# A change to a kernel

A Trainium2 kernel in raw Bass. Each change is traced through the code before it is run; then its result is given, and at the end why.

## The inputs

From the reference program:

~~~python
kernel_name = 'mk_flamingo_gated_d1_seqx_r4_f1fa02'
~~~

The reference program's inputs, by name, type and shape:

~~~text
x: float32 [4, 512, 512]
ctx_2048: float32 [4, 512, 512]
g_xattn: float32 [1]
g_ffn: float32 [1]
L0_xattn_ln_w: float32 [512]
L0_xattn_ln_b: float32 [512]
L0_xattn_wq: float32 [2048, 512]
L0_xattn_wq_scale: float32 []
L0_xattn_q_in_scale: float32 [512]
L0_xattn_wqx: float32 [2048, 512]
L0_xattn_wqx_scale: float32 []
L0_xattn_qx_in_scale: float32 [512]
L0_xattn_wk: float32 [1024, 512]
L0_xattn_wk_scale: float32 []
L0_xattn_k_in_scale: float32 [512]
L0_xattn_wv: float32 [1024, 512]
L0_xattn_wv_scale: float32 []
L0_xattn_v_in_scale: float32 [512]
L0_xattn_w_kv_x: float32 [2048, 512]
L0_xattn_qln_w: float32 [128]
L0_xattn_qln_b: float32 [128]
L0_xattn_kln_w: float32 [128]
L0_xattn_kln_b: float32 [128]
L0_xattn_qxln_w: float32 [128]
L0_xattn_qxln_b: float32 [128]
L0_xattn_kxln_w: float32 [128]
L0_xattn_kxln_b: float32 [128]
L0_xattn_wproj: float32 [512, 4096]
L0_xattn_proj_w_scale: float32 []
L0_xattn_proj_in_scale: float32 []
L0_xattn_proj_smooth: float32 [4096]
L0_ffn_w_gate_up: float32 [4096, 512]
L0_ffn_w_down: float32 [512, 2048]
~~~

## The kernel

This version passes the check below. Parts that the changes do not touch are left out, as marked.

~~~python
from contextlib import ExitStack
import concourse.bass as bass
from concourse import mybir
ALU = mybir.AluOpType
ACT = mybir.ActivationFunctionType
AX = mybir.AxisListType.X
F32 = mybir.dt.float32
F16 = mybir.dt.float16
BF16 = mybir.dt.bfloat16
U16 = mybir.dt.uint16
RMAX = bass.bass_isa.ReduceOp.max
EPS = 1e-5
MAGIC = 12582912.0
NB, S, DM, D, NG = 4, 512, 512, 128, 8
NT = NB * 4
NIT = NB * NG
SLOTS = 16
NSLOT = NIT * SLOTS
# ... lines 19 to 24 left out
FIRST, PAST = -28, NSLOT + 20
PVLAG = 9
PVS = ((0,), (1,), (2, 3), ())
GEMM_AT = 7
TILES = ((0, 0), (0, 1), (1, 0), (1, 1), (2, 0), (2, 1), (3, 0), (3, 1))
# ... lines 30 to 39 stand in the diff
SCALE_AT = {"sum": 303, "whole": 308, "fac": 310}
FLAG_AT = {"sum": 306, "whole": 324, "fac": 326}
# ... lines 42 to 60 left out
def tiles_at(n, step=0):
    it, j = divmod(n - GEMM_AT + 2 * SLOTS, SLOTS)
    return [(it, *TILES[j // 2])] if j % 2 == step and 0 <= it < NIT else []
def heads_at(n):
    out = []
    for o in range(6):
        it, j = divmod(n - HEADS_AT[o] + SLOTS, SLOTS)
        if j == 0 and 0 <= it < NIT:
# ... lines 69 to 75 stand in the diff
        it, j = divmod(n - after - TILE_LOAD[t] + 2 * SLOTS, SLOTS)
        if j == 0 and 0 < it < NG:
            out.append((it, t))
    return out
def prep_at(n, what):
    return [(it, t) for it, t in tiles_of(n, PREP[what]) if t < 4]
# ... lines 82 to 84 left out
    it, j = divmod(n - KV_AT[what] + 2 * SLOTS, SLOTS)
    return [it] if j == 0 and 0 < it < NG else []
def x_steps(n, what):
    b, at = divmod(n, NG * SLOTS)
# ... lines 89 to 91 left out
def out_at(n):
    hc, t = divmod(n - PVLAG, 4)
    return [hc] if 0 <= hc < NHC and t == 2 else []
def pairs_at(n, when):
    pair, j = divmod(n - when, 8)
    return [pair] if j == 0 and 0 <= pair < NHC // 2 else []
def stored(pairs, i):
    return 16 * ((pairs - i + 2) // 3)
SUMS = [("sum", "wgu", j, j) for j in range(32)] + [("sum", "wd", j, 32 + j) for j in range(16)]
SPLITS = [("split", "wp", j, j) for j in range(32)]
JOBS = [t for i in range(16) for t in SUMS[3 * i:3 * i + 3] + SPLITS[2 * i:2 * i + 2]]
# ... lines 103 to 105 left out
LAST_SPLIT = max(m for m, job in enumerate(JOBS) if job[0] == "split")
LAST_SUM = max(m for m, job in enumerate(JOBS) if job[0] == "sum")
def job_slots():
    scale = JOBS.index(("scale", None, 0, 0))
    at = {JOBS_FROM + m * 8 // 3: m for m in range(scale)}
# ... lines 111 to 114 left out
def job_tables():
    value, before = {}, {}
# ... lines 117 to 123 left out
    for m, (what, _, _, _) in enumerate(JOBS):
        i = (K0 + m) % 2
        before[m] = (store.get(i), summed.get(i))
# ... lines 127 to 135 left out
        elif what == "split":
            for name in ("l_hi", "l_lo", f"l_st{i}", "l_ab"):
                up(name, m)
# ... lines 139 to 144 stand in the diff
        now = [("AB"[half], it * 4 + tt) for it, tt, half in tiles_at(n)]
        now += [("T", it * 6 + o) for it, o in heads_at(n)]
        now += [("X", 4 * b + kt) for b, kt in x_steps(n, "turn")]
        now += [("W", it) for it in kv_at(n, "whole")] + [("C", b) for b, _ in x_steps(n, "cxw")]
        now += [("S", 0)] * (n == SCALE_AT["whole"]) + [("F", 0)] * (n == FLAG_AT["whole"])
        order += [(n, use) for use in now]
    bank, older = {}, {}
    last = {k: ("X0", 0) for k in range(4)}
    turn = [5, 6, 7, 0, 1, 2, 3]
    for n, use in order:
# ... lines 155 to 158 left out
        bank[use] = k
        if k in last:
            older[use] = last[k]
        last[k] = use
    return bank, older, [last[k] for k in range(4)]
BANK, OLDER, RAMP_LAST = ring_tables()
# ... lines 165 to 172 left out
    def wait_ge(self, sem, value):
        if value > self.passed.get(sem, 0):
            self.passed[sem] = value
            self.e.wait_ge(self.sems[sem], value)
    def done(self, instruction):
        self.links += 1
        instruction.then_inc(self.sems[self.name], 1)
        self.e.wait_ge(self.sems[self.name], self.links)
SEMS = (
    "const x_ld ctx_ld w_ld0 w_ld1 raw_ld0 raw_ld1 raw_ld2 w_st0 w_st1 cat_st0 cat_st1 cat_st2 l_st0 l_st1 "
# ... lines 183 to 190 stand in the diff
).split()
def flamingo(nc, x, ctx, w4, wkv, lnp, insc, hln, smooth, scal, wp, wgu, wd, ident, out):
    ws = nc.dram_tensor("ws", (NG, 128, 8192), F16, kind="Internal").ap()
    catd = nc.dram_tensor("catd", (NB, 128, 32, S), F16, kind="Internal").ap()
    wpld = nc.dram_tensor("wpld", (128, 32, 512), F16, kind="Internal").ap()
    wgt = nc.dram_tensor("wgt", (128, 32, 512), BF16, kind="Internal").ap()
    wdt = nc.dram_tensor("wdt", (128, 16, 512), BF16, kind="Internal").ap()
    with ExitStack() as top:
        psum = top.enter_context(nc.psum_tensor("psum", [128, 8, 512], F32))
        def sbt(stack, name, shape, dt):
            return stack.enter_context(nc.sbuf_tensor(name, shape, dt))
# ... lines 202 to 206 left out
        ratio = c("ratio", [128, 4, 6])
# ... lines 208 to 214 left out
        wmean, magic = c("wmean", [128, 3, 5]), c("magic", [128, 1])
# ... lines 216 to 223 left out
        raw = [c(f"raw{i}", [128, 768]) for i in range(3)]
# ... lines 225 to 232 left out
        xh = [a(f"xh{i}", [128, 4, 6, 128]) for i in range(2)]
        ast, bst = [a(f"ast{i}", [128, 2, 6]) for i in range(2)], [a(f"bst{i}", [128, 6]) for i in range(2)]
        ars, brs = [a(f"ars{i}", [128, 2, 4]) for i in range(2)], [a(f"brs{i}", [128, 2, 2]) for i in range(2)]
        y32 = [a(f"y32_{i}", [128, 512]) for i in range(2)]
        qk = [a(f"qk{i}", [128, 6, 2, 512], F16) for i in range(2)]
        first = qk[1][:, 0, 0, :].bitcast(F32)
# ... lines 239 to 248 left out
        cy = [a(f"cy{i}", [128, 1024], BF16) for i in range(3)]
# ... lines 250 to 267 left out
        wgs = xqt[:].rearrange("p a b c -> p (a b c)").rearrange("p (k n) -> p k n", k=4)
        cat = [wbt[:, i, :].rearrange("p (k n) -> p k n", k=32) for i in range(2)]
        xr2 = [raw[i][:, 0:512] for i in range(2)]
        late_src = {"wgu": wgu, "wd": wd, "wp": wp}
        SB = lambda n: psum[:, n % 4, :]
        OB = psum[:, 4, :]
        PJ = psum[:, 0, :]
        TR = psum[:, 1, :].bitcast(BF16)
        DN = psum[:, 2, :]
# ... lines 277 to 280 left out
        XBANK = lambda b, kt: psum[:, BANK["X", 4 * b + kt], :] if b > 0 else psum[:, kt, :]
        def out_place(hc):
            it, s = divmod(hc, 4)
            b, g = divmod(it, NG)
            return it, s, b, s // 2 * 16 + g * 2 + s % 2
        def pt_part(n):
# ... lines 287 to 294 stand in the diff
                                ("cat_st2", stored(NHC // 2, 2))):
                q.wait_ge(name, value)
        def weights_over(q):
            q.wait_ge("gb", NIT * 4)
            q.wait_ge("cx_lo", NB * 4)
            q.wait_ge("l_ab", JV["l_ab", LAST_SPLIT])
            for m in (len(JOBS) - 2, len(JOBS) - 1):
                q.wait_ge(f"l_st{(K0 + m) % 2}", JV[f"l_st{(K0 + m) % 2}", m])
        def sp_program(handle):
# ... lines 304 to 308 left out
            def load_ctx(b):
                q.wait_ge("x_tr", 4 * b + 4)
                e.dma_start(xt[:], ctx[b]).then_inc(s["ctx_ld"], 16)
            def load_raw(it, t):
                k = place_of(it, t)
                q.wait_ge("w_dn", k - 2)
                src = wkv[it][:, (t - 4) * 512:(t - 3) * 512] if t >= 4 else w4[it][:, t * 768:(t + 1) * 768]
                e.dma_start(raw[k % 3][:, 0:src.shape[1]], src).then_inc(s[f"raw_ld{k % 3}"], 16)
            def store_w(it, k):
                cols = slice(k * 1024, (k + 1) * 1024)
                q.wait_ge("w_dn", it * 6 + 6)
                e.dma_start(ws[it][:, cols], wbt[:, it % 2, cols]).then_inc(s[f"w_st{it % 2}"], 16)
            def load_w(it, k):
                cols = slice(k * 1024, (k + 1) * 1024)
# ... lines 323 to 344 left out
            def store_job(m):
                what, src, j, _ = JOBS[m]
                i = (K0 + m) % 2
                if what == "tern":
                    q.wait_ge("l_t2", JV["l_t2", m])
                    dst = wgt if src == "wgu" else wdt
                    e.dma_start(dst[:, j, :], raw[i][:, 512:768].bitcast(BF16)).then_inc(s[f"l_st{i}"], 16)
                elif what == "split":
                    q.wait_ge("l_lo", JV["l_lo", m])
                    e.dma_start(wpld[:, j], raw[i][:, 512:768].bitcast(F16)).then_inc(s[f"l_st{i}"], 16)
            def load_cat(u):
                b, h = divmod(u, 2)
                if u >= 2:
                    q.wait_ge("pj", 2 * (u - 2) + 2)
# ... lines 359 to 385 stand in the diff
                nw, j = divmod(n + 8 + 2 * SLOTS, SLOTS)
                if j < 8 and NG <= nw < NIT:
                    load_w(nw, j)
                for pair in pairs_at(n, OUT_AT["store"]):
                    _, _, b, ft = out_place(2 * pair)
                    q.wait_ge("o_q", 2 * pair + 2)
                    e.dma_start(catd[b][:, ft:ft + 2, :], cy[pair % 3][:].bitcast(F16).rearrange(
                        "p (f t) -> p f t", f=2)).then_inc(s[f"cat_st{pair % 3}"], 16)
                for it, t in tiles_of(n, 0):
# ... lines 395 to 401 stand in the diff
                for b, _ in x_steps(n, "ctx"):
                    load_ctx(b)
# ... lines 404 to 406 left out
                m = JOB_AT.get(n - 3, -1)
                if m >= 0:
# ... lines 409 to 426 stand in the diff
            for T in range(NT + 2):
                if 0 < T < NT and T % 2 == 1 and T // 2 + 2 < NT // 2:
                    load_cat(T // 2 + 2)
                if T + 2 < NT:
                    load_x2(T + 2)
# ... lines 432 to 437 left out
        def pe_program(handle):
            q = Queue(handle, "pe_own", s)
            e = q.e
            def read(kind, i):
                if kind == "A":
# ... lines 443 to 449 stand in the diff
                    q.wait_ge("xy", 16)
                elif kind == "X":
                    q.wait_ge("xy", 4 * i + 4)
                elif kind == "W":
                    q.wait_ge("wxf", i + 1)
                elif kind == "C":
                    q.wait_ge("cxf", i + 1)
# ... lines 457 to 459 left out
                if use in OLDER:
                    read(*OLDER[use])
# ... lines 462 to 474 stand in the diff
                free_bank(("S", 0))
                q.wait_ge("l_r", 1)
                e.matmul(psum[:, BANK["S", 0], 0:2], ones[:], wsc[:, 0:2], start=True, stop=True).then_inc(s["l_ar"], 1)
# ... lines 478 to 482 left out
            def x_turn(b, kt):
                bank = XBANK(b, kt)
# ... lines 485 to 487 left out
                for t in range(4):
                    q.wait_ge("x_n", 4 * b + t + 1)
                    ins = e.transpose(bank[:, t * 128:(t + 1) * 128], xt[:, t, kt * 128:(kt + 1) * 128], idf[:])
                ins.then_inc(s["x_tr"], 1)
            def gemm(it, tt, part):
                b, i, n = it // NG, it % 2, it * 4 + tt
                xv = xq[b % 2][:].bitcast(F16)
                if part == 0:
# ... lines 496 to 502 stand in the diff
                    free_bank(("B", n))
                if part < 3 and tt == 0:
                    q.wait_ge("x_q", xq_value(b, (0, 1, 3)[part]))
                if part == 3 and tt == 0:
                    q.wait_ge("cx_lo", 4 * b + 4)
                    if b == 0:
                        q.wait_ge("w_dn", it * 6 + 6)
                bank = psum[:, BANK["A" if part < 2 else "B", n], :]
                ts = slice(tt * 128, (tt + 1) * 128)
                if part < 3:
                    for v, o0, c0, c1 in ([(0, 0, 0, 256)], [(1, 256, 256, 512)],
                                          [(2, 0, 512, 640), (3, 128, 640, 768)])[part]:
                        for kt in range(4):
                            for h in range(2):
                                ins = e.matmul(bank[:, o0:o0 + c1 - c0], xv[:, v, kt * 512 + tt * 128:kt * 512 + (tt + 1) * 128],
                                               wb[i][:, h, kt, c0:c1], start=kt == 0 and h == 0, stop=kt == 3 and h == 1)
                        if v == 1:
                            ins.then_inc(s["ga"], 1)
                else:
                    for kt in range(4):
                        for k, (u, w) in enumerate(((0, 0), (0, 1), (1, 0))):
                            ins = e.matmul(bank[:, 256:512], ctxh[:, u, kt, ts], wkvb[i][:, w, kt, :],
                                           start=kt == 0 and k == 0, stop=kt == 3 and k == 2)
                    ins.then_inc(s["gb"], 1)
            def head(it, o):
# ... lines 528 to 534 stand in the diff
            def scores(n):
                it, sl_ = divmod(n, SLOTS)
                att, h, st = sl_ // 8, sl_ // 4 % 2, sl_ % 4
                i, jq, jk = it % 2, att * 2 + h, 4 + att
                q.wait_ge("hd_lo", it * 6 + max(HEAD_ORDER.index(jq), HEAD_ORDER.index(jk)) + 1)
                q.wait_ge("lo", n - 3)
# ... lines 541 to 543 left out
                for k, (u, w) in enumerate(((0, 0), (0, 1), (1, 0))):
                    ins = e.matmul(SB(n), qk[i][:, jq, u, ss], qk[i][:, jk, w, :], start=k == 0, stop=k == 2)
                ins.then_inc(s["scores"], 1)
            def pv(hc, t):
                it, att = hc // 4, hc % 4 // 2
                if t == 0:
                    for k in range(4):
                        q.wait_ge(f"tr{k}", 16 * (hc + 1))
                    q.wait_ge("vx_lo", it * 4 + 4)
                    q.wait_ge("o_y", hc)
                src, v = pt[hc % 2], vv[it % 3]
                for k, (u, w) in enumerate(((0, 0), (0, 1), (1, 0))):
                    ins = e.matmul(OB, v[:, t, u, att, :], src[:, w, t, :], start=t == 0 and k == 0, stop=t == 3 and k == 2)
                if t == 3:
                    ins.then_inc(s["pv"], 1)
            flag_value = []
            def project(T, k0, k1):
# ... lines 561 to 567 stand in the diff
                        q.wait_ge("flag", 1)
                        flag_value.append(e.value_load(flag[0:1, 0:1], min_val=0, max_val=1))
# ... lines 570 to 578 left out
            def turn_h1(T):
# ... lines 580 to 582 left out
                for kt in range(4):
                    ins = e.transpose(TR[:, kt * 128:(kt + 1) * 128], h1b[:, kt * 128:(kt + 1) * 128], idb[:])
                ins.then_inc(s["h1_tr"], 1)
            def gate_up(T, k):
# ... lines 587 to 593 stand in the diff
                        ins = e.matmul(dst, h1t[T % 2][:, kt, :], wgs[:, kt, c0:c0 + 512], start=kt == 0, stop=kt == 3)
                ins.then_inc(s["gu"], 1)
            def turn_h2(T, half_):
# ... lines 597 to 599 left out
                for k in range(8):
                    c0 = half_ * 1024 + k * 128
                    ins = e.transpose(TR2[:, k * 128:(k + 1) * 128], hq[:, c0:c0 + 128], idb[:])
                ins.then_inc(s["h2_tr"], 1)
            def down(T):
# ... lines 605 to 607 left out
                for k in range(16):
                    ins = e.matmul(DN, hqt[T % 2][:, k, :], wds[:, k, :], start=k == 0, stop=k == 15)
# ... lines 610 to 617 stand in the diff
                hc, t = divmod(n - PVLAG, 4)
                if 0 <= hc < NHC:
                    for u in PVS[t]:
                        pv(hc, u)
                for step in range(2):
                    for it, tt, half in tiles_at(n, step):
# ... lines 624 to 630 left out
                for b, _ in x_steps(n, "cxw"):
# ... lines 632 to 640 left out
            for T in range(NT + 2):
# ... lines 642 to 657 left out
                if T == 0:
                    q.wait_ge("o_y", NHC)
# ... lines 660 to 666 stand in the diff
                if 0 < T < NT:
                    turn_h1(T)
        def dve_program(handle):
            q = Queue(handle, "dve_own", s)
            e = q.e
            def factor(bank, whole, fac, kind, n):
# ... lines 673 to 687 left out
            def head_sums(it, t):
                k = place_of(it, t)
                r, h = raw[k % 3], 2 if t >= 4 else 5
                src = r[:, 0:512].rearrange("p (k n) -> p k n", k=2)[:, :, 0:128] if t >= 4 else \
                    r[:, 0:640].rearrange("p (k n) -> p k n", k=5)
                q.wait_ge(f"raw_ld{k % 3}", JV[f"raw_ld{k % 3}", k])
                q.wait_ge("wc", k - 2)
                return e.tensor_reduce(wmean[:, k % 3, 0:h], src, AX, ALU.add)
# ... lines 696 to 703 stand in the diff
                                       apply_absolute_value=True)
                if t == 5:
                    q.done(last)
                    e.tensor_tensor(wmx[:, it, 0:1], wmx[:, it, 2:3], wmx[:, it, 3:4], ALU.max).then_inc(s["wxp"], 1)
            def kv_factor(it):
                k = place_of(it, 4) % 3
                factor(WBANK(it), wmx[:, it, 1:2], wfa[:, it:it + 1], "wx", it)
                q.wait_ge("wxf", it + 1)
                q.wait_ge("wx_pt", 2 * it + 2)
                e.tensor_scalar(wmean[:, k:k + 2, 0:2], wmean[:, k:k + 2, 0:2], -1.0 / D, wfa[:, it:it + 1],
                                ALU.mult, ALU.mult).then_inc(s["wm"], 2)
# ... lines 715 to 730 left out
            def x_quant(b, k):
                part, step = divmod(k, 5)
# ... lines 733 to 754 left out
            def v_lo(it, tt):
                n, ix = it * 4 + tt, it % 3
                bank = psum[:, BANK["B", n], :]
                q.wait_ge("vh", n + 1)
                e.scalar_tensor_tensor(vv[ix][:, tt, 1], bank.rearrange("p (a b) -> p a b", a=2)[:, :, 128:256], VSCALE,
                                       vv[ix][:, tt, 0], ALU.mult, ALU.subtract).then_inc(s["vx_lo"], 1)
            def stats_a(it, tt):
# ... lines 762 to 764 left out
                bank = psum[:, BANK["A", n], :].rearrange("p (a h i) -> p a i h", a=2, h=2)
                e.bn_stats(ast[n % 2][:, 0, :], bank[:, 0])
                e.bn_stats(ast[n % 2][:, 1, :], bank[:, 1]).then_inc(s["a_st"], 1)
            def stats_b(it, tt):
# ... lines 769 to 771 left out
                bank = psum[:, BANK["B", n], :].rearrange("p (h i) -> p i h", h=2)
# ... lines 773 to 780 left out
            def norm_b(it, tt):
                n = it * 4 + tt
                q.wait_ge("vh", n + 1)
                q.wait_ge("b_rs", n + 1)
                q.wait_ge("hd_tr", (it - 1) * 6)
                e.tensor_tensor(xh[it % 2][:, tt, 4:6, :],
                                psum[:, BANK["B", n], :].rearrange("p (h i) -> p h i", h=2)[:, :, 0:128],
                                brs[n % 2][:, 1, :].unsqueeze(2).broadcast_to([128, 2, 128]),
                                ALU.mult).then_inc(s["b_n"], 1)
            def row_max(n):
                q.wait_ge("scores", n + 1)
                q.wait_ge("exp", n - 7)
                e.tensor_reduce(nmx[:, n % 8:n % 8 + 1], SB(n), AX, ALU.max, negate=True).then_inc(s["mx"], 1)
            def recip(n):
                k = slice(n % 8, n % 8 + 1)
                q.wait_ge("exp", n + 1)
                e.reciprocal(psm[:, k], psm[:, k]).then_inc(s["rc"], 1)
            def lo(n):
                k = n % 4
                q.wait_ge("hi", n + 1)
                e.scalar_tensor_tensor(pp[k][:, 1, :], SB(n), prs[:, n % 8:n % 8 + 1], pp[k][:, 0, :],
# ... lines 802 to 815 stand in the diff
                ins.then_inc(s["o_w"], 1)
            def job(m):
                what, src, j, _ = JOBS[m]
                i = (K0 + m) % 2
                f, o = raw[i][:, 0:512], raw[i][:, 512:768]
                if what in ("sum", "scale"):
                    return
                stored, summed = JB[m]
                if what == "tern":
                    ob = o.bitcast(BF16)[:, 0:512]
                    q.wait_ge("l_t1", JV["l_t1", m])
                    q.wait_ge(f"l_st{i}", JV[f"l_st{i}", stored])
# ... lines 828 to 843 left out
                    q.done(e.tensor_scalar(wsc[:, k:k + 1], psum[:, BANK["S", 0], k - 4:k - 3], 1.0 / size, EPS, ALU.mult, ALU.max))
# ... lines 845 to 918 left out
            for v in range(4):
                e.tensor_tensor(ysc[:, v, :], rins[:, v, :], lnp_s[:, 0:4], ALU.mult)
                ins = e.tensor_tensor(ybi[:, v, :], rins[:, v, :], lnp_s[:, 4:8], ALU.mult)
# ... lines 922 to 929 left out
            for h, v in enumerate(RATIO_OF):
                e.tensor_scalar(ratio[:, :, h], insc_s[:, v, :], cm[:, v:v + 1], (1.0, 1.0, 1.0, 8.0)[v], ALU.mult, ALU.mult)
# ... lines 932 to 934 left out
            q.wait_ge("pre_a", 1)
            e.tensor_tensor(cproj[:], cproj[:], tg[:, 0:1], ALU.mult)
# ... lines 937 to 949 stand in the diff
            q.wait_ge("pre_f", 1)
            q.done(e.tensor_scalar(hf[:], hf[:], float(D) ** -0.25, None, ALU.mult))
# ... lines 952 to 974 stand in the diff
                    if half == 0:
                        stats_a(it, tt)
                    else:
                        stats_b(it, tt)
            for n in range(FIRST, PAST):
                if 0 <= n - 1 < NSLOT:
                    recip(n - 1)
                if 0 <= n < NSLOT:
                    row_max(n)
                if 0 <= n - 2 < NSLOT:
# ... lines 985 to 991 stand in the diff
                    head_means(it, kt)
                for it, t in kv_prep_at(n, "part"):
                    kv_part(it, t)
                for it in kv_at(n, "fac"):
                    kv_factor(it)
# ... lines 997 to 1006 left out
                for b, _ in x_steps(n, "cxf"):
# ... lines 1008 to 1029 left out
        def act_program(handle):
            q = Queue(handle, "act_own", s)
            e = q.e
            def x_turned(b, kt, v):
                q.wait_ge("x_tr", 4 * b + kt + 1)
                q.wait_ge("const_ready", 1)
                if b >= 2 and kt == 0:
# ... lines 1037 to 1053 stand in the diff
                q.wait_ge("gb", (it - 1) * 4)
                q.wait_ge(f"w_st{i}", 128 * (it // 2))
                e.activation(wb[i][:, 0, kt, :], raw[k % 3][:], ACT.Copy).then_inc(s["w_hi"], 1)
            def kv_mid(it, t):
                k = place_of(it, t)
                q.wait_ge("wm", k + 1)
                r = raw[k % 3][:, 0:512].rearrange("p (k n) -> p k n", k=2)
                for kt in range(2):
                    e.activation(r[:, kt, 0:128], r[:, kt, 0:128], ACT.Identity, bias=wmean[:, k % 3, kt:kt + 1],
                                 scale=wfa[:, it:it + 1])
                e.activation(r[:, :, 128:256], r[:, :, 128:256], ACT.Copy, scale=wfa[:, it:it + 1]).then_inc(s["wc"], 1)
            def kv_hi(it, t):
                k, i = place_of(it, t), it % 2
                q.wait_ge("wc", k + 1)
                q.wait_ge("gb", (it - 1) * 4)
                q.wait_ge(f"w_st{i}", 128 * (it // 2))
                e.activation(wkvb[i][:, 0, 2 * t - 8:2 * t - 6], raw[k % 3][:, 0:512].rearrange("p (k n) -> p k n", k=2),
                             ACT.Copy).then_inc(s["w_hi"], 1)
            def ctx_mid(b, kt):
                q.wait_ge("cxf", b + 1)
                e.activation(xt[:, kt, :], xt[:, kt, :], ACT.Copy, scale=cfa[:, b:b + 1]).then_inc(s["cx_md"], 1)
            def ctx_hi(b, kt):
                q.wait_ge("cx_md", 4 * b + kt + 1)
                q.wait_ge("gb", b * NG * 4)
                e.activation(ctxh[:, 0, kt, :], xt[:, kt, :], ACT.Copy).then_inc(s["cx_hi"], 1)
            def v_hi(it, tt):
                n, ix = it * 4 + tt, it % 3
                bank = psum[:, BANK["B", n], :]
                q.wait_ge("b_st", n + 1)
# ... lines 1083 to 1088 stand in the diff
                q.wait_ge("hd_tr", n + 1)
                q.wait_ge("hd_lo", n - 1)
                e.activation(y32[n % 2][:], psum[:, BANK["T", n], :], ACT.Identity, bias=hb[:, vec:vec + 1],
                             scale=hw[:, vec:vec + 1]).then_inc(s["y32"], 1)
            def exps(n):
                k = slice(n % 8, n % 8 + 1)
                q.wait_ge("mx", n + 1)
                q.wait_ge("sc", n - 7)
                e.activation(SB(n), SB(n), ACT.Exp, bias=nmx[:, k], accum_out=psm[:, k]).then_inc(s["exp"], 1)
            def scale(n):
# ... lines 1099 to 1102 left out
            def hi(n):
# ... lines 1104 to 1106 left out
            def o_out(hc):
# ... lines 1108 to 1112 left out
                e.activation(cy[hc // 2 % 3][:, hc % 2 * 512:(hc % 2 + 1) * 512], OB, ACT.Copy,
                             scale=f).then_inc(s["o_y"], 1)
            def job(m):
# ... lines 1116 to 1118 left out
                if what == "sum":
                    q.wait_ge(f"raw_ld{i}", JV[f"raw_ld{i}", K0 + m])
                    e.activation(f, f, ACT.Abs, accum_out=wsum[:, col:col + 1]).then_inc(s["l_sum"], 1)
                elif what == "tern":
                    k = 6 if src == "wgu" else 7
                    q.wait_ge(f"raw_ld{i}", JV[f"raw_ld{i}", K0 + m])
                    q.wait_ge("l_sc", 1)
                    e.activation(f, f, ACT.Identity, bias=magic[:], scale=wsc[:, k:k + 1]).then_inc(s["l_t1"], 1)
                elif what == "split":
                    q.wait_ge("l_lo", JV["l_lo", m])
                    e.activation(f, o.bitcast(F16)[:, 0:512], ACT.Abs, accum_out=lsum[:, j:j + 1]).then_inc(s["l_ab"], 1)
# ... lines 1130 to 1156 stand in the diff
                    scale(n - 1)
                if 0 <= n < NSLOT:
                    exps(n)
                if 0 <= n - 1 < NSLOT:
# ... lines 1161 to 1166 stand in the diff
                for it, o in heads_at(n):
                    head_y(it, o)
                for b, kt in x_steps(n, "turn"):
                    x_turned(b, kt, 0)
                    x_turned(b, kt, 1)
# ... lines 1172 to 1181 stand in the diff
                    kv_mid(it, t)
                for it, t in kv_prep_at(n, "hi"):
                    kv_hi(it, t)
# ... lines 1185 to 1221 left out
        def pool_program(handle):
            q = Queue(handle, "pool_own", s)
            e = q.e
# ... lines 1225 to 1237 stand in the diff
                f = kfac[it % 4]
                q.wait_ge("cxf", b + 1)
                q.wait_ge("wxf", g + 1)
                q.wait_ge("o_y", (it - 3) * 4)
                e.tensor_scalar(f[:, 0:1], cmx[:, b, 1:2], wmx[:, g, 1:2], 2.0 ** -20, ALU.mult, ALU.mult)
                q.done(e.tensor_scalar(f[:, 1:2], cfa[:, b:b + 1], wfa[:, g:g + 1], 1.0, ALU.mult, ALU.mult))
                e.tensor_scalar(eps6[it % 4][:, 5:6], f[:, 1:2], f[:, 1:2], EPS * D, ALU.mult, ALU.mult)
                e.tensor_scalar(f[:, 2:4], aco[:, 16 + 2 * g:18 + 2 * g], f[:, 0:1], 8.0,
                                ALU.mult, ALU.mult).then_inc(s["gf"], 1)
# ... lines 1247 to 1249 left out
            def w_lo(it, kt):
                k, i = place_of(it, kt), it % 2
                q.wait_ge("w_hi", k + 1)
                e.tensor_tensor(wb[i][:, 1, kt, :], raw[k % 3][:], wb[i][:, 0, kt, :], ALU.subtract).then_inc(s["w_dn"], 1)
            def kv_lo(it, t):
                k, i, h = place_of(it, t), it % 2, slice(2 * t - 8, 2 * t - 6)
                q.wait_ge("w_hi", k + 1)
                e.tensor_tensor(wkvb[i][:, 1, h], raw[k % 3][:, 0:512].rearrange("p (k n) -> p k n", k=2),
                                wkvb[i][:, 0, h], ALU.subtract).then_inc(s["w_dn"], 1)
# ... lines 1259 to 1271 left out
            def rstd_a(it, tt):
                n = it * 4 + tt
                rs = ars[n % 2]
                q.wait_ge("a_st", n + 1)
                q.wait_ge("a_n", n - 1)
                q.wait_ge("gf", it + 1)
                q.done(e.tensor_tensor(rs[:, 0, :].rearrange("p (a h) -> p a h", h=2),
                                       ast[n % 2][:].rearrange("p a (h k) -> p a h k", k=3)[:, :, :, 2],
                                       eps6[it % 4][:, 0:4].rearrange("p (a h) -> p a h", h=2), ALU.add))
                e.tensor_tensor(rs[:, 1, :], rs[:, 0, :], mhalf[:, 0:4], ALU.pow).then_inc(s["a_rs"], 1)
            def rstd_b(it, tt):
# ... lines 1283 to 1289 stand in the diff
                e.tensor_tensor(rs[:, 1, :], rs[:, 0, :], mhalf[:, 0:2], ALU.pow).then_inc(s["b_rs"], 1)
            def head_hi(it, o):
                j, n = HEAD_ORDER[o], it * 6 + o
                q.wait_ge("y32", n + 1)
                q.wait_ge("scores", (it - 1) * SLOTS)
                e.tensor_scalar(qk[it % 2][:, j, 0, :], y32[n % 2][:], 1.0, 1.0, ALU.mult,
                                ALU.mult).then_inc(s["hd_hi"], 1)
            def head_lo(it, o):
                j, n = HEAD_ORDER[o], it * 6 + o
# ... lines 1299 to 1308 stand in the diff
                i = (K0 + m) % 2
                if what == "split":
                    q.wait_ge(f"raw_ld{i}", JV[f"raw_ld{i}", K0 + m])
                    e.tensor_scalar(wps[:, j, :], raw[i][:, 0:512], 1.0, 1.0, ALU.mult, ALU.mult).then_inc(s["l_hi"], 1)
            q.wait_ge("pre_v", 1)
            q.done(e.partition_all_reduce(rcm[:], cm[:], 128, RMAX))
            e.partition_all_reduce(hm[:], ha[:], 128, RMAX).then_inc(s["pre_p"], 1)
# ... lines 1316 to 1331 stand in the diff
                    if half == 0:
                        rstd_a(it, tt)
                    else:
                        rstd_b(it, tt)
# ... lines 1336 to 1341 stand in the diff
                for it in kv_at(n, "spread"):
                    w_spread(it)
                for it, kt in prep_at(n, "lo"):
                    w_lo(it, kt)
                for it, t in kv_prep_at(n, "lo"):
# ... lines 1347 to 1410 left out
~~~

## The check

Each version is built for the chip and then run in the instruction-level simulator with its race detector on. The run must end, and the outputs must be finite and agree with the reference within bounds. A version can fail by a data race, a semaphore race, a deadlock, NaN or inf, wrong values, a read of memory that it has not written, or a refusal by the build. The simulator fills memory that was never written with NaN and refuses most reads of bytes that still belong to an earlier tile.

## Change 1, to the kernel above

~~~diff
--- before.py
+++ after.py
@@ -30,10 +30,12 @@
 HEADS_AT = (9, 12, 14, 16, 18, 22)
 FACTORS_AT = 7
 TILE_LOAD = (-8, -4, -3, -1, -13, -12)
-PREP = {"mean": 2, "near": 3, "far": 4, "hi": 5, "lo": 6}
+PREP = {"mean": 2, "rest": 3, "hi": 4, "lo": 5}
 KV_AT = {"spread": -10, "whole": -9, "fac": -8}
 KV_PREP = {"part": 2, "mid": 6, "hi": 7, "lo": 8}
 STORE_W = 8
+ACT_NORM = 9 * 4
+WG_AT, CAT_AT, X2_AT = (444, 488), (472, 496), 506
 RAMP = -4
 OUT_AT = {"clip": 17, "field": 18, "step": 19, "add": 20, "sub": (21, 23), "store": 26}
 JOBS_FROM, TERN_FROM = 92, 309
@@ -69,7 +71,7 @@
             out.append((it, o))
     return out
 def place_of(it, t):
-    return it * 6 + (t if it == 0 else (t + 2) % 6)
+    return it * 6 + ((0, 3, 4, 5, 1, 2)[t] if it == 0 else (t + 2) % 6)
 def tiles_of(n, after):
     out = []
     for t in (4, 5, 0, 1, 2, 3):
@@ -139,6 +141,9 @@
             store[i] = summed[i] = m
     return value, before
 JV, JB = job_tables()
+def wait_b_n(q, tiles):
+    q.wait_ge("b_n", min(tiles, ACT_NORM))
+    q.wait_ge("b_na", tiles - ACT_NORM)
 def ring_tables():
     order = []
     for n in range(FIRST, PAST):
@@ -183,8 +188,8 @@
     "wg_ld wd_ld wpl_ld cat_ld0 cat_ld1 x2_ld0 x2_ld1 o_st0 o_st1 "
     "pre_v pre_p pre_a pre_h pre_r pre_f pre_w const_ready x_mv x_rs x_n x_tr xy x_w x_q "
     "cx_pt cxp cxs cxw cxf cx_md cx_hi cx_lo wxp wxs wxw wxf wx_pt wm wc w_hi w_dn gf "
-    "ga gb vh vx_lo a_st b_st a_rs b_rs a_n b_n hd_tr y32 hd_hi hd_lo "
-    "scores mx exp rc sc hi lo tr0 tr1 tr2 tr3 pv o_y o_w o_q "
+    "ga gb vh vx_lo a_st b_st a_rs b_rs a_n b_n b_na hd_tr y32 hd_hi hd_lo "
+    "scores mx exp rc sc hi lo tr0 tr1 tr2 tr3 pv o_y o_c o_w o_q "
     "l_sum l_r l_ar l_sc l_t1 l_t2 l_hi l_lo l_ab l_fr l_fa flag "
     "id_b pj x1 f_mv f_rs h1b h1_tr h1t gu sl hh hx h2m hq m3 h2_tr hqt dn fin "
     "pe_own dve_own act_own pool_own sp_own"
@@ -287,8 +292,9 @@
             return pt[n // 4 % 2][:].rearrange("p u t s -> p (u t) s")[:, :, n % 4 * 128:(n % 4 + 1) * 128]
         s = {name: top.enter_context(nc.semaphore("s_" + name)) for name in SEMS}
         def attention_over(q):
+            wait_b_n(q, NIT * 4)
             for name, value in (("pv", NHC), ("o_q", NHC), ("lo", NSLOT), ("hi", NSLOT), ("exp", NSLOT),
-                                ("vx_lo", NIT * 4), ("hd_lo", NIT * 6), ("a_n", NIT * 4), ("b_n", NIT * 4),
+                                ("vx_lo", NIT * 4), ("hd_lo", NIT * 6), ("a_n", NIT * 4),
                                 ("x_q", xq_value(NB - 1, 3)),
                                 ("tr0", NSLOT * 4), ("tr1", NSLOT * 4), ("tr2", NSLOT * 4), ("tr3", NSLOT * 4),
                                 ("cat_st0", stored(NHC // 2, 0)), ("cat_st1", stored(NHC // 2, 1)),
@@ -359,27 +365,33 @@
                 for i in range(3):
                     q.wait_ge(f"cat_st{i}", stored((b + 1) * NG * 2, i))
                 e.dma_start(cat[u % 2][:], catd[b][:, :, h * 256:(h + 1) * 256]).then_inc(s[f"cat_ld{u % 2}"], 16)
+            def load_cat_part(u, k):
+                q.wait_ge("gb", (NIT - 1 + u) * 4)
+                for i in range(3):
+                    q.wait_ge(f"cat_st{i}", stored(NG * 2, i))
+                e.dma_start(cat[u][:, 4 * k:4 * k + 4, :], catd[0][:, 4 * k:4 * k + 4, u * 256:(u + 1) * 256]).then_inc(
+                    s[f"cat_ld{u}"], 16)
             def load_x2(T):
                 q.wait_ge("x1", T - 1)
                 e.dma_start(xr2[T % 2], x[T * 128:(T + 1) * 128, :]).then_inc(s[f"x2_ld{T % 2}"], 16)
-            def load_wg(i):
-                q.wait_ge("gb", (NIT - NG * (1 - i)) * 4)
+            def load_wg(c):
+                q.wait_ge("gb", (NIT - NG * (c < 8)) * 4)
                 for m in (len(JOBS) - 2, len(JOBS) - 1):
                     q.wait_ge(f"l_st{(K0 + m) % 2}", JV[f"l_st{(K0 + m) % 2}", m])
-                e.dma_start(wgs[:, 2 * i:2 * i + 2, :], wgt[:, 16 * i:16 * i + 16, :].rearrange(
-                    "p (k c) n -> p k (c n)", k=2)).then_inc(s["wg_ld"], 16)
+                e.dma_start(wgs[:, c // 4, c % 4 * 1024:(c % 4 + 1) * 1024].rearrange("p (c n) -> p c n", c=2),
+                            wgt[:, 2 * c:2 * c + 2, :]).then_inc(s["wg_ld"], 16)
             for dst, src in ((idf[:], ident), (lnp_s[:], lnp), (insc_s[:], insc), (hln_s[:], hln),
                              (smo_s[:], smooth), (scal_s[:], scal)):
                 e.dma_start(dst, src).then_inc(s["const"], 16)
             load_x(0)
-            for t in range(4):
-                load_raw(0, t)
-            load_ctx(0)
+            load_raw(0, 0)
             load_raw(0, 4)
             load_raw(0, 5)
+            load_raw(0, 1)
+            load_ctx(0)
+            load_raw(0, 2)
+            load_raw(0, 3)
             load_raw(1, 4)
-            for k in range(8):
-                store_w(0, k)
             for n in range(FIRST, PAST):
                 if 0 <= n - 3 < NSLOT:
                     turn(n - 3)
@@ -395,7 +407,7 @@
                     load_raw(it, t)
                 for k in range(8):
                     it, at = divmod(n - STORE_W - k + 2 * SLOTS, SLOTS)
-                    if at == 0 and 0 < it < NG:
+                    if at == 0 and 0 <= it < NG:
                         store_w(it, k)
                 for b, _ in x_steps(n, "load"):
                     load_x(b)
@@ -409,18 +421,15 @@
                     store_job(m)
                     if m + 2 < len(JOBS):
                         load_job(m + 2)
-                if n == NSLOT - SLOTS:
-                    q.wait_ge("gb", (NIT - 1) * 4)
-                    load_cat(0)
-                elif n == NSLOT - SLOTS + 3:
-                    load_wg(0)
-                elif n == NSLOT - SLOTS + 12:
-                    q.wait_ge("l_ab", JV["l_ab", LAST_SPLIT])
-                    load_x2(0)
-                    load_x2(1)
-                    load_wg(1)
+                for i in range(2):
+                    if 0 <= n - WG_AT[i] < 8:
+                        load_wg(8 * i + n - WG_AT[i])
+                    if 0 <= n - CAT_AT[i] < 8:
+                        load_cat_part(i, n - CAT_AT[i])
+                    if n == X2_AT + i:
+                        q.wait_ge("l_ab", JV["l_ab", LAST_SPLIT])
+                        load_x2(i)
             weights_over(q)
-            load_cat(1)
             attention_over(q)
             e.dma_start(wds[:], wdt).then_inc(s["wd_ld"], 16)
             e.dma_start(wpl[:], wpld).then_inc(s["wpl_ld"], 16)
@@ -443,7 +452,7 @@
                     q.wait_ge("a_n", i + 1)
                 elif kind == "B":
                     q.wait_ge("vx_lo", i + 1)
-                    q.wait_ge("b_n", i + 1)
+                    wait_b_n(q, i + 1)
                 elif kind == "T":
                     q.wait_ge("y32", i + 1)
                 elif kind == "X0":
@@ -462,13 +471,13 @@
             def w_whole(it):
                 if it:
                     free_bank(("W", it))
-                else:
-                    q.wait_ge("cxf", 1)
                 q.wait_ge("wxs", it + 1)
                 e.matmul(WBANK(it), ones[:], spread[:], start=True, stop=True).then_inc(s["wxw"], 1)
             def c_whole(b):
                 if b:
                     free_bank(("C", b))
+                else:
+                    q.wait_ge("wxf", 1)
                 q.wait_ge("cxs", b + 1)
                 e.matmul(CBANK(b), ones[:], spread[:], start=True, stop=True).then_inc(s["cxw"], 1)
             def scale_whole():
@@ -496,7 +505,7 @@
                     free_bank(("A", n))
                     if tt == 0:
                         if b == 0:
-                            q.wait_ge("w_dn", it * 6 + (6 if it else 4))
+                            q.wait_ge("w_dn", it * 6 + 6)
                         else:
                             q.wait_ge(f"w_ld{i}", 128 * ((it - NG) // 2 + 1))
                 if part == 2:
@@ -528,7 +537,10 @@
                 j, n = HEAD_ORDER[o], it * 6 + o
                 free_bank(("T", n))
                 bank = psum[:, BANK["T", n], :]
-                q.wait_ge("a_n" if j < 4 else "b_n", it * 4 + 4)
+                if j < 4:
+                    q.wait_ge("a_n", it * 4 + 4)
+                else:
+                    wait_b_n(q, it * 4 + 4)
                 for tt in range(4):
                     ins = e.transpose(bank[:, tt * 128:(tt + 1) * 128], xh[it % 2][:, tt, j, :], idf[:])
                 ins.then_inc(s["hd_tr"], 1)
@@ -561,7 +573,7 @@
                 u = T // 2
                 rows = cat[u % 2][:, :, T % 2 * 128:(T % 2 + 1) * 128]
                 if k0 == 0:
-                    q.wait_ge(f"cat_ld{u % 2}", 16 * (u // 2 + 1))
+                    q.wait_ge(f"cat_ld{u % 2}", 128 + 16 * (u // 2))
                     q.wait_ge("x1", T)
                     if T == 0:
                         q.wait_ge("l_hi", JV["l_hi", LAST_SPLIT])
@@ -587,7 +599,7 @@
                 n = T * 4 + k
                 pa, pu = AB[n % 2]
                 q.wait_ge("h1t", T + 1)
-                q.wait_ge("wg_ld", 32)
+                q.wait_ge("wg_ld", 256)
                 q.wait_ge("hh", n - 1)
                 for dst, c0 in ((pa, k * 512), (pu, 2048 + k * 512)):
                     for kt in range(4):
@@ -610,8 +622,8 @@
                 ins.then_inc(s["dn"], 1)
             for kt in range(4):
                 x_turn(0, kt)
+            w_whole(0)
             c_whole(0)
-            w_whole(0)
             for n in range(FIRST, PAST):
                 if 0 <= n < NSLOT:
                     scores(n)
@@ -660,7 +672,7 @@
                     q.wait_ge("y32", NIT * 6)
                     q.wait_ge("vx_lo", NIT * 4)
                     q.wait_ge("a_n", NIT * 4)
-                    q.wait_ge("b_n", NIT * 4)
+                    wait_b_n(q, NIT * 4)
                 if 0 <= T - 1 < NT:
                     for k in range(4):
                         gate_up(T - 1, k)
@@ -696,8 +708,14 @@
             def head_means(it, t):
                 k = place_of(it, t)
                 q.done(head_sums(it, t))
-                e.scalar_tensor_tensor(wmean[:, k % 3, :], wmean[:, k % 3, :], -1.0 / D, ratio[:, t, 0:5],
-                                       ALU.mult, ALU.mult).then_inc(s["wm"], 1)
+                q.done(e.scalar_tensor_tensor(wmean[:, k % 3, :], wmean[:, k % 3, :], -1.0 / D, ratio[:, t, 0:5],
+                                              ALU.mult, ALU.mult))
+                for v in range(2):
+                    cols = raw[k % 3][:, v * 256:(v + 1) * 256].rearrange("p (h n) -> p h n", h=2)
+                    ins = e.scalar_tensor_tensor(cols, cols, ratio[:, t, 2 * v:2 * v + 1],
+                                                 wmean[:, k % 3, 2 * v:2 * v + 2].unsqueeze(2).broadcast_to([128, 2, 128]),
+                                                 ALU.mult, ALU.add)
+                ins.then_inc(s["wm"], 1)
             def kv_part(it, t):
                 head_sums(it, t).then_inc(s["wx_pt"], 1)
                 last = e.tensor_reduce(wmx[:, it, t - 2:t - 1], raw[place_of(it, t) % 3][:, 0:512], AX, ALU.max,
@@ -802,14 +820,12 @@
                                        ALU.mult, ALU.subtract).then_inc(s["lo"], 1)
             def out_step(pair, step):
                 y, tmp = cy[pair % 3][:], cc[:]
-                q.wait_ge("o_y", 2 * pair + 2)
-                q.wait_ge("o_w", 4 * pair + step)
+                q.wait_ge("o_c", pair + 1)
+                q.wait_ge("o_w", 3 * pair + step)
                 if step == 0:
-                    ins = e.tensor_scalar(y, y, 448.0, -448.0, ALU.min, ALU.max)
-                elif step == 1:
                     q.wait_ge("o_q", 2 * pair)
                     ins = e.tensor_scalar(tmp.bitcast(U16), y.bitcast(U16), 0x7F80, None, ALU.bitwise_and)
-                elif step == 2:
+                elif step == 1:
                     ins = e.tensor_scalar(tmp, tmp, 24.0, 0.375, ALU.mult, ALU.max)
                 else:
                     ins = e.tensor_tensor(y, y, tmp, ALU.add)
@@ -937,13 +953,14 @@
             e.reciprocal(cv2[:], cv2[:])
             e.reciprocal(hf[:], hm2[:]).then_inc(s["const_ready"], 1)
             q.wait_ge("const_ready", 1)
+            kv_part(0, 4)
+            kv_part(0, 5)
             head_means(0, 0)
-            head_means(0, 1)
-            head_means(0, 2)
             e.tensor_tensor(hr2[:, 0:2], hf[:, 0:2], hm2[:, 2:4], ALU.mult)
             e.tensor_tensor(hr2[:, 2:4], hf[:, 2:4], hm2[:, 0:2], ALU.mult).then_inc(s["pre_r"], 1)
             for t in range(4):
                 x_norm(0, t)
+            kv_factor(0)
             for col, v in ((0, 0), (1, 0), (2, 1), (3, 1), (4, 2)):
                 for i in range(4):
                     e.tensor_scalar(eps6[i][:, col:col + 1], cv2[:, v:v + 1], EPS * D, None, ALU.mult)
@@ -952,23 +969,24 @@
             e.scalar_tensor_tensor(hw[:], hln_s[:, :, 0], float(D) ** 0.5, hf[:], ALU.mult, ALU.mult)
             e.tensor_tensor(hb[:], hln_s[:, :, 1], hf[:], ALU.mult).then_inc(s["pre_w"], 1)
             x_quant_first(0)
-            head_means(0, 3)
+            head_means(0, 1)
             for kt in range(4):
                 ctx_part(0, kt)
             ctx_max(0)
             x_quant_first(1)
+            head_means(0, 2)
             ctx_factor(0)
-            kv_part(0, 4)
-            kv_part(0, 5)
             x_quant_first(2)
-            kv_factor(0)
+            head_means(0, 3)
             x_quant_first(3)
             def norms(n):
                 for it, tt, half in tiles_at(n):
                     if half == 0:
                         norm_a(it, tt)
+                    elif it * 4 + tt < ACT_NORM:
+                        norm_b(it, tt)
+                        v_lo(it, tt)
                     else:
-                        norm_b(it, tt)
                         v_lo(it, tt)
             def stats(n):
                 for it, tt, half in tiles_at(n):
@@ -985,7 +1003,7 @@
                     lo(n - 2)
                 for tiles, at in ((stats, n - 1), (norms, n - 2)) if n < RAMP else ((norms, n - 2), (stats, n - 1)):
                     tiles(at)
-                for k, step in enumerate(("clip", "field", "step", "add")):
+                for k, step in enumerate(("field", "step", "add")):
                     for pair in pairs_at(n, OUT_AT[step]):
                         out_step(pair, k)
                 for it, kt in prep_at(n, "mean"):
@@ -1037,17 +1055,13 @@
                     q.wait_ge("gb", (b - 1) * NG * 4)
                 e.activation(xq[b % 2][:, v, kt * 512:(kt + 1) * 512], XBANK(b, kt), ACT.Identity,
                              bias=ybi[:, v, kt:kt + 1], scale=ysc[:, v, kt:kt + 1]).then_inc(s["xy"], 1)
-            def w_mid(it, kt, first, last):
+            def w_mid(it, kt):
                 k = place_of(it, kt)
                 q.wait_ge("wm", k + 1)
-                for h in range(first, last):
-                    cols = raw[k % 3][:, h * 128:(h + 1) * 128]
-                    if h < 5:
-                        ins = e.activation(cols, cols, ACT.Identity, bias=wmean[:, k % 3, h:h + 1], scale=ratio[:, kt, h:h + 1])
-                    else:
-                        ins = e.activation(cols, cols, ACT.Copy, scale=ratio[:, kt, h:h + 1])
-                if last == 6:
-                    ins.then_inc(s["wc"], 1)
+                e.activation(raw[k % 3][:, 512:640], raw[k % 3][:, 512:640], ACT.Identity, bias=wmean[:, k % 3, 4:5],
+                             scale=ratio[:, kt, 4:5])
+                e.activation(raw[k % 3][:, 640:768], raw[k % 3][:, 640:768], ACT.Copy,
+                             scale=ratio[:, kt, 5:6]).then_inc(s["wc"], 1)
             def w_hi(it, kt):
                 k, i = place_of(it, kt), it % 2
                 q.wait_ge("wc", k + 1)
@@ -1083,6 +1097,14 @@
                 q.wait_ge("pv", 4 * (it - 3) + 4)
                 e.activation(vv[ix][:, tt, 0], bank.rearrange("p (a b) -> p a b", a=2)[:, :, 128:256], ACT.Copy,
                              scale=VSCALE).then_inc(s["vh"], 1)
+            def norm_b(it, tt):
+                n = it * 4 + tt
+                q.wait_ge("b_rs", n + 1)
+                q.wait_ge("hd_tr", (it - 1) * 6)
+                bank = psum[:, BANK["B", n], :]
+                e.activation(xh[it % 2][:, tt, 4, :], bank[:, 0:128], ACT.Copy, scale=brs[n % 2][:, 1, 0:1])
+                e.activation(xh[it % 2][:, tt, 5, :], bank[:, 256:384], ACT.Copy,
+                             scale=brs[n % 2][:, 1, 1:2]).then_inc(s["b_na"], 1)
             def head_y(it, o):
                 n = it * 6 + o
                 vec = HEAD_VEC[HEAD_ORDER[o]]
@@ -1130,27 +1152,21 @@
             q.wait_ge("const", 96)
             e.activation(tg[:], scal_s[:, 6:8], ACT.Tanh).then_inc(s["pre_a"], 1)
             q.wait_ge("const_ready", 1)
-            for t in range(2):
-                w_mid(0, t, 0, 6)
-                w_hi(0, t)
+            w_mid(0, 0)
+            w_hi(0, 0)
             for kt in range(4):
                 x_turned(0, kt, 0)
-            for kt in range(4):
-                x_turned(0, kt, 1)
-            w_mid(0, 2, 0, 6)
-            w_hi(0, 2)
-            for kt in range(4):
-                x_turned(0, kt, 2)
-            w_mid(0, 3, 0, 6)
-            w_hi(0, 3)
-            for kt in range(4):
-                x_turned(0, kt, 3)
+            for t in (4, 5):
+                kv_mid(0, t)
+                kv_hi(0, t)
+            for v in range(1, 4):
+                for kt in range(4):
+                    x_turned(0, kt, v)
+                w_mid(0, v)
+                w_hi(0, v)
             for kt in range(4):
                 ctx_mid(0, kt)
                 ctx_hi(0, kt)
-            for t in (4, 5):
-                kv_mid(0, t)
-                kv_hi(0, t)
             q.wait_ge("pre_w", 1)
             for n in range(FIRST, PAST):
                 if 0 <= n - 1 < NSLOT:
@@ -1161,6 +1177,9 @@
                     hi(n - 1)
                 for hc in out_at(n):
                     o_out(hc)
+                for it, tt, half in tiles_at(n - 2):
+                    if half == 1 and it * 4 + tt >= ACT_NORM:
+                        norm_b(it, tt)
                 for it, tt, half in tiles_at(n - 1):
                     if half == 1:
                         v_hi(it, tt)
@@ -1172,10 +1191,8 @@
                 for b, kt in x_steps(n - 1, "turn"):
                     x_turned(b, kt, 2)
                     x_turned(b, kt, 3)
-                for it, kt in prep_at(n, "near"):
-                    w_mid(it, kt, 0, 3)
-                for it, kt in prep_at(n, "far"):
-                    w_mid(it, kt, 3, 6)
+                for it, kt in prep_at(n, "rest"):
+                    w_mid(it, kt)
                 for it, kt in prep_at(n, "hi"):
                     w_hi(it, kt)
                 for it, t in kv_prep_at(n, "mid"):
@@ -1225,13 +1242,13 @@
             def w_spread(it):
                 q.wait_ge("wxp", it + 1)
                 q.wait_ge("wxw", it)
-                q.wait_ge("cxw", 1)
+                if it:
+                    q.wait_ge("cxw", 1)
                 e.tensor_scalar(spread[:], idf[:], wmx[:, it, 0:1], 1.0, ALU.mult, ALU.mult).then_inc(s["wxs"], 1)
             def c_spread(b):
                 q.wait_ge("cxp", b + 1)
                 q.wait_ge("cxw", b)
-                if b:
-                    q.wait_ge("wxw", NG)
+                q.wait_ge("wxw", NG if b else 1)
                 e.tensor_scalar(spread[:], idf[:], cmx[:, b, 0:1], 1.0, ALU.mult, ALU.mult).then_inc(s["cxs"], 1)
             def group_factors(it):
                 b, g = divmod(it, NG)
@@ -1283,7 +1300,7 @@
                 n = it * 4 + tt
                 rs = brs[n % 2]
                 q.wait_ge("b_st", n + 1)
-                q.wait_ge("b_n", n - 1)
+                wait_b_n(q, n - 1)
                 q.wait_ge("gf", it + 1)
                 q.done(e.tensor_tensor(rs[:, 0, :], bst[n % 2][:].rearrange("p (h k) -> p h k", k=3)[:, :, 2],
                                        eps6[it % 4][:, 4:6], ALU.add))
@@ -1299,10 +1316,14 @@
                 q.wait_ge("hd_hi", n + 1)
                 e.tensor_tensor(qk[it % 2][:, j, 1, :], y32[n % 2][:], qk[it % 2][:, j, 0, :],
                                 ALU.subtract).then_inc(s["hd_lo"], 1)
+            def out_clip(pair):
+                y = cy[pair % 3][:]
+                q.wait_ge("o_y", 2 * pair + 2)
+                e.tensor_scalar(y, y, 448.0, -448.0, ALU.min, ALU.max).then_inc(s["o_c"], 1)
             def out_sub(hc):
                 half_ = slice(hc % 2 * 512, (hc % 2 + 1) * 512)
                 y, tmp = cy[hc // 2 % 3][:, half_], cc[:, half_]
-                q.wait_ge("o_w", hc // 2 * 4 + 4)
+                q.wait_ge("o_w", hc // 2 * 3 + 3)
                 e.tensor_tensor(y.bitcast(F16), y, tmp, ALU.subtract).then_inc(s["o_q"], 1)
             def job(m):
                 what, _, j, _ = JOBS[m]
@@ -1316,16 +1337,17 @@
             x_rstd(0)
             q.wait_ge("pre_r", 1)
             e.tensor_tensor(hf[:], hr2[:], root[:], ALU.pow).then_inc(s["pre_f"], 1)
-            for t in range(3):
-                w_lo(0, t)
+            w_spread(0)
+            w_lo(0, 0)
+            kv_lo(0, 4)
+            kv_lo(0, 5)
             c_spread(0)
+            w_lo(0, 1)
+            group_factors(0)
+            w_lo(0, 2)
             w_lo(0, 3)
-            w_spread(0)
             for kt in range(4):
                 ctx_lo(0, kt)
-            group_factors(0)
-            kv_lo(0, 4)
-            kv_lo(0, 5)
             for n in range(FIRST, PAST):
                 ph, j = divmod(n, SLOTS)
                 for it, tt, half in tiles_at(n - 1):
@@ -1336,6 +1358,8 @@
                 for it, o in heads_at(n - 1):
                     head_hi(it, o)
                     head_lo(it, o)
+                for pair in pairs_at(n, OUT_AT["clip"]):
+                    out_clip(pair)
                 for k in range(2):
                     for pair in pairs_at(n, OUT_AT["sub"][k]):
                         out_sub(2 * pair + k)
~~~

### Trace

1. The diff, in order.
- PREP, `ACT_NORM` = 36, `WG_AT`, `CAT_AT`, `X2_AT`: head-weight steps become mean/rest/hi/lo at 2/3/4/5, and the tail loads get slots.
- `place_of` for it 0: order t = 0, 4, 5, 1, 2, 3 over `raw[k % 3]`.
- `wait_b_n`; new semaphores `b_na`, `o_c`; `attention_over` uses the helper.
- SP: `load_cat_part`, `load_wg(c)` in 16 pieces, new prologue load order, `store_w(0, k)` moved into the loop, tail loads spread out.
- PE: waits on `b_n` replaced; `w_whole(0)` before `c_whole(0)`; `w_dn` 6 for it 0; `cat_ld` and `wg_ld` counts.
- DVE: `head_means` scales raw[0:512]; three out steps; prologue reordered; `norm_b` only for tiles below 36.
- ACT: shorter `w_mid`; new `norm_b` on bank B, writing `xh` 4 and 5; prologue reordered.
- Pool: `spread` waits, `wait_b_n` in `rstd_b`, `out_clip`, prologue reordered.

2. Places for it 0. t = 0, 4, 5, 1, 2, 3 take k = 0..5. SP loads in that order, then (1,4) as k = 6. `w_dn` waits for k = 3, 4, 5, 6 are 1, 2, 3, 4. ACT emits `wc` and `w_hi` in the order 0, 4, 5, 1, 2, 3, and Pool emits `w_dn` in the same order. `wm` becomes 1 after `head_means(0,0)`, 3 after `kv_factor(0)` (slots 1:3 of `wmean`), then 4, 5, 6. The counts name the right tiles.

3. Can the new prologue block? DVE runs both `kv_part`, `head_means(0,0)`, `x_norm`, `kv_factor(0)`. The factor needs `wxw`, which needs PE past four `x_turn` (x_n = 4, already issued) and Pool's `w_spread(0)` (wxp from `kv_part(0,5)`). Next `head_means(0,1)` needs load k = 3, hence w_dn 1, hence ACT's first `w_hi`. `ctx_max` gives cxp; Pool's `c_spread(0)` stands before `w_lo(0,1)`; PE's `c_whole(0)` needs wxf 1. `head_means(0,2)` needs w_dn 2 from `kv_lo(0,4)`, already ahead on Pool. `group_factors(0)` waits for cxf 1, and neither `head_means(0,2)` nor `ctx_factor(0)` depends on a later Pool item. No cycle in the printed lines.

4. `spread` and the early whole-matrix banks. `c_spread(0)` waits wxw 1, so PE has read the first matrix. `w_spread(1)` waits wxw 1 and cxw 1. `c_whole(0)` waits wxf 1, the mirror of the removed cxf wait. The definitions of WBANK(0) and CBANK(0) are left out; if they share a bank, wxf orders the reuse.

5. Is the in-place `head_means` right? The raw sum is `q.done`; the scaled mean is `q.done`; then cols·ratio + wmean is formed for pairs of 128 columns. One ratio per pair agrees with the gemm, where columns 0:256 use variant 0 and 256:512 use variant 1. The operands are [128,2,128] with a [128,1] scalar. `wm` rises on the last write. ACT waits for it, handles 512:768, and `w_hi` then waits `wc`. Closed.

6. Steady preparation: for it ≥ 1, t5 has mid/hi/lo at offsets -6, -5, -4, and t0 has rest/hi/lo at -5, -4, -3. Order is kept on ACT and Pool. `store_w(0,k)` satisfies n - 8 - k + 32 = 0, so n = -24..-17, inside the loop. `kv_hi(2,4)` is at n = -6 and waits w_st0 128, which those eight stores supply.

7. Out path. Pool's clip waits o_y 2·pair+2 and raises o_c. DVE waits o_c, then o_w 3·pair + 0, 1, 2; `out_sub` waits 3·pair + 3. For pair 0 that is 3; for pair 63 it is 192. Closed.

8. Tail loads. `cat[0]`: gb ≥ 124 covers it 30, the last user of buffer 0; `cat[1]`: gb ≥ 128. Each gets 8·16 = 128, and u = 2 expects 144. `wgs`: 16·16 = 256; pieces 0..7 fill k = 0, 1 after gb 96, pieces 8..15 fill k = 2, 3 after gb 128. `load_wg(0)` at n = 444 waits for the last two job stores on the same SP queue. Whether those stores are issued before 444 depends on the ternary job spacing, in left-out lines. That stays undecided.

9. Counts of b_n and b_na. At 36 tiles the helper waits b_n 36; at 37 it adds b_na 1; at 128 it waits 36 and 92. `rstd_b(n)` waits for n - 1 tiles, so `brs[n % 2]` is free. `free_bank` after B waits both vx_lo and the norm, so PE cannot overwrite early.

10. Who reads bank B of tile 36 on the new path? `stats_b` (DVE) raises b_st. ACT's `v_hi` waits `b_st` n + 1 = 37, reads columns 128:256 and 384:512, and raises vh. DVE's `v_lo` waits only `q.wait_ge("vh", n + 1)` and reads the same bank. ACT's new `norm_b` waits `b_rs` 37 and hd_tr (it-1)·6, then reads columns 0:128 and 256:384 of that bank on all 128 partitions.

11. Does anything order `v_lo(36)` against ACT `norm_b(36)`? b_rs comes from Pool, which waited b_st, the norm counts for n - 1, and gf; none of these contains vx_lo of tile 36. In the other direction `v_lo` does not wait b_na. vh was raised by ACT before `norm_b` was issued, so vh does not cover it. Both fall at slot T + 2: DVE `norms(n - 2)` and ACT `tiles_at(n - 2)`. Both become ready right after vh and b_rs, with no edge either way.

12. Are two reads harmless? The columns are disjoint and neither side writes PSUM, so no bytes are corrupted by a plain memory rule. But the Trainium skill's page on PSUM says ScalarE and VectorE accesses to one bank × quadrant at the same time collide, read with read included and disjoint columns included, and that the hardware does not stall. The old DVE `norm_b` waited `vh` although it reads nothing `v_hi` makes, and `v_hi` waits `b_st` although it needs no statistics. Those waits kept the two engines' reads of bank B apart; the new pair has no such wait. The suspicion stands for tiles 36 to 127.

13. Weighing: weights, counts and the prologue close; the job spacing is unseen. The one fault shown by printed lines is the unordered ACT `norm_b` and DVE `v_lo` access to one PSUM bank, first met at tile 36. The remaining doubt is whether the detector counts a read against a read. Forecast: a race report of the PSUM bank kind.

Verdict before the run: it fails with a data race (chance of passing: 40 in 100).

### Result

The version failed with a data race.

~~~text
PsumBankConflict: PSUM bank conflict (core 0): Activation READ(psum) and the earlier DVE READ(psum) both use PSUM bank 7, partitions 0-31, and nothing orders them: the earlier instruction is DVE instruction #1001 and engine Activation is only synchronized with DVE instructions through #999.
Prior Instruction I-18591 : DVE TensorScalarPtr wait:S[s_vh]>=37 out=[dt.float16@vv0_set+256:[[2048, 128], [1, 256]]] in=[dt.float32@psum_set+3712:[[4096, 128], [256, 2], [1, 128]], 0.00006103515625, dt.float16@vv0_set:[[2048, 128], [1, 256]]] op0=AluOpType.mult reverse0=False op1=AluOpType.subtract reverse1=False apply_transpose=False is_tensor_scalar_addr=False is_scalar_tensor_tensor=True is_tensor_tensor_scan=False negate_second_output=False  update:S[s_vx_lo]++1
Current Instruction I-25535 : ACT Activation wait:S[s_b_rs]>=37 out=[dt.float32@xh1_set+512:[[3072, 128], [1, 128]]] in=[dt.float32@psum_set+3584:[[4096, 128], [1, 128]], 0, dt.float32@brs0_set+2:[[4, 128], [1, 1]], 0] func=ActivationFunctionType.Copy 
~~~

## Trying a fix

Steps 11 and 12 found it. DVE #1001 is `v_lo(36)`, waiting `s_vh` 37; the Activation read waiting `s_b_rs` 37 is the new `norm_b(36)`. Both read bank 7, and Activation knows DVE only through #999. Activation must wait for tile 36's `vx_lo`.

~~~diff
--- before.py
+++ after.py
@@ -1103,4 +1103,5 @@
                 q.wait_ge("hd_tr", (it - 1) * 6)
                 bank = psum[:, BANK["B", n], :]
+                q.wait_ge("vx_lo", n + 1)
                 e.activation(xh[it % 2][:, tt, 4, :], bank[:, 0:128], ACT.Copy, scale=brs[n % 2][:, 1, 0:1])
                 e.activation(xh[it % 2][:, tt, 5, :], bank[:, 256:384], ACT.Copy,
~~~

Each `v_lo` raises `vx_lo` once, so `n + 1` names this tile's read. DVE reaches `v_lo` at the same slot after work that needs only `exp`, `hi` and `vh` counts ACT has already issued, so no cycle appears. PE already waits for both `vx_lo` and `b_na` before reusing the bank. The remaining risk is a later fault the first stop hid, chiefly in the tail loads and left-out job spacing; a pass is likelier. Chance of passing: 80 in 100.

The patched version passed the check.

The pass confirms that waiting for `vx_lo` orders the two reads without a deadlock; the patched version was not run on a chip. The patch cures the fault: only the overlap of `v_lo` and `norm_b` goes, and ScalarE keeps `norm_b`. The forecast's "needs only `exp`, `hi` and `vh` counts" is false: `row_max(n)` also waits `scores` from PE. That closes no cycle, since `exps(n)` already waits `mx`.

## Why change 1 failed

By the Trainium skill's PSUM page, ScalarE and VectorE reads of one bank × quadrant at once collide, even at disjoint columns, with an error and mostly wrong data. In the passing kernel both reads were on DVE, and `norm_b` waited `vh`, which kept it behind ACT's `v_hi`. The results would be harmed on a chip when the two reads overlap in time; the change was not run there.

The trace in hindsight. The forecast was right. Steps 10 and 11 decided it, and they hold. The message settles the doubt in step 13: the detector does count a read against a read. Step 4 on the shared bank and step 8 on the job spacing rested on left-out lines. The failing run does not settle the job spacing, but the patched version keeps those lines and passed the check, which clears both for the simulator only.

To carry over. When a change puts two accesses to one PSUM bank and 32-partition quadrant on different engines, check that a wait, direct or through a chain of waits, holds the later one until the earlier has completed, even if both only read, and at disjoint columns.
